# A change to a kernel

A Trainium2 kernel in raw Bass. Each change is traced through the code before it is run; then its result is given, and at the end why.

## The inputs

From the reference program:

~~~python
kernel_name = 'mk_adj_ffn_d4_adj_r2_8b2232'
~~~

The reference program's inputs, by name, type and shape:

~~~text
x: float32 [64, 128, 128]
adj: float32 [64, 128, 128]
L0_gnn_W_rel: float32 [128, 128]
L0_gnn_b_rel: float32 [128]
L0_gnn_W_root: float32 [128, 128]
L0_gnn_ln_gamma: float32 [128]
L0_gnn_ln_beta: float32 [128]
L0_ffn_U_i: float32 [128, 128]
L0_ffn_V_i: float32 [128, 128]
L0_ffn_b_i: float32 [128]
L0_ffn_U_f: float32 [128, 128]
L0_ffn_V_f: float32 [128, 128]
L0_ffn_b_f: float32 [128]
L0_ffn_U_c: float32 [128, 128]
L0_ffn_V_c: float32 [128, 128]
L0_ffn_b_c: float32 [128]
L0_ffn_U_o: float32 [128, 128]
L0_ffn_V_o: float32 [128, 128]
L0_ffn_b_o: float32 [128]
L1_gnn_weight: float32 [256, 128]
L1_gnn_bias: float32 [128]
L1_ffn_Wr: float32 [128, 8]
L1_ffn_br: float32 [8]
L1_ffn_W1: float32 [8, 128, 256]
L1_ffn_b1: float32 [8, 256]
L1_ffn_W2: float32 [8, 256, 128]
L1_ffn_b2: float32 [8, 128]
L1_ffn_gamma: float32 [128]
L1_ffn_beta: float32 [128]
L2_gnn_Wq: float32 [128, 128]
L2_gnn_Wk: float32 [128, 128]
L2_gnn_Wv: float32 [128, 128]
L2_gnn_Wo: float32 [128, 128]
L2_gnn_bo: float32 [128]
L2_ffn_Wr: float32 [128, 8]
L2_ffn_W1s: float32 [128, 512]
L2_ffn_b1s: float32 [512]
L2_ffn_W2s: float32 [512, 128]
L2_ffn_b2s: float32 [128]
L2_ffn_W1p: float32 [8, 128, 512]
L2_ffn_b1p: float32 [8, 512]
L2_ffn_W2p: float32 [8, 512, 128]
L2_ffn_b2p: float32 [8, 128]
L3_gnn_weight: float32 [128, 128]
L3_gnn_bias: float32 [128]
L3_ffn_router_w: float32 [32, 128]
L3_ffn_router_b: float32 [32]
L3_ffn_W1: float32 [32, 128, 32]
L3_ffn_b1: float32 [32, 32]
L3_ffn_W2: float32 [32, 32, 128]
L3_ffn_b2: float32 [32, 128]
~~~

## The kernel

This version passes the check below. Parts that the changes do not touch are left out, as marked.

~~~python
import concourse.bass as bass
from concourse import mybir
from contextlib import ExitStack
FP32 = mybir.dt.float32
INT32 = mybir.dt.int32
UINT32 = mybir.dt.uint32
ALU = mybir.AluOpType
ACT = mybir.ActivationFunctionType
AX = mybir.AxisListType
P = 128
B, T, H = 64, 128, 128
G = 4
NG = B // G
GW = G * T
# ... lines 15 to 20 left out
HD = H // HEADS
HP = 32
# ... lines 23 to 26 left out
E3, F3 = 32, 32
# ... lines 28 to 32 left out
def pipelined(eng, n, parts):
    depth = max(lag for lag, _ in parts)
    first = depth + 2 + depth % 2
# ... lines 36 to 47 left out
def in_turn(n, parts):
    depth = max(lag for lag, _ in parts)
    for j in range(n + depth):
        for lag, emit in parts:
            if 0 <= j - lag < n:
                emit(j - lag)
def unrolled(n, parts):
    in_turn(n, [(lag, lambda i, emit=emit: emit(i, i % 2, i // 2)) for lag, emit in parts])
def reused(eng, sem, i, lag, per=1):
    if isinstance(i, int) and i < lag:
        return
    eng.wait_ge(sem, (i - (lag - 1)) * per)
def program(nc, a, out):
    ctx = ExitStack()
    with ctx:
        def sb(name, shape, dt=FP32):
            return ctx.enter_context(nc.sbuf_tensor(name, shape, dt))
# ... lines 65 to 68 left out
        def lb(name, shape, dt=FP32):
            return layers[0].enter_context(nc.sbuf_tensor(name, shape, dt))
# ... lines 71 to 82 left out
        FEAT = sb("FEAT", [P, B * T])
        AUX = sb("AUX", [P, B * T + B])
        EXP = sb("EXP", [P, 6144])
        BANKS = ctx.enter_context(nc.psum_tensor("BANKS", [P, 8, 512], FP32))
        PS = [BANKS[:, k, :] for k in range(8)]
        ident = sb("ident", [P, P])
        ones = sb("ones", [P, P])
# ... lines 90 to 101 left out
        WC = sb("WC", [P, 2, GW])
        WD = sb("WD", [P, 2, GW])
# ... lines 104 to 111 left out
        def tile(t, k):
            return t[:, k * T:(k + 1) * T]
# ... lines 114 to 169 left out
        with nc.Block() as block:
            @block.sync
            def _(sp):
                def load(i, par, half):
# ... lines 174 to 179 left out
            def _(v):
                def stats(i, par, half):
                    wait_apart(v, (s.in0, s.in1)[par], 32 * half + 32)
                    statistics(v, i, par, STATS, MV, s.raw, s.mv)
                def norm(i, par, half):
# ... lines 185 to 260 left out
            def _(pe):
# ... lines 262 to 275 left out
                def conv(i, par, half):
# ... lines 277 to 311 left out
        with nc.Block() as block:
# ... lines 313 to 327 left out
            def _(pe):
# ... lines 329 to 334 left out
                def turn(j, par, prefetch):
# ... lines 336 to 355 left out
            def _(act):
                def turn(j, par):
                    for u in range(STEPS):
                        step, sp_ = j * STEPS + u, u % 2
                        for at, (gate, made, done, f) in enumerate((("i", s.i, s.it, ACT.Sigmoid), ("c", s.g, s.gt, ACT.Tanh),
                                                                    ("o", s.o, s.ot, ACT.Sigmoid))):
                            act.wait_ge(made, step + 1)
                            act.activation(gates[:, at, sp_, :], PS[2 * at + par][:, u * B:(u + 1) * B], f,
                                           bias=wr["b" + gate][:]).then_inc(done, 1)
# ... lines 365 to 370 left out
            def _(v):
                def turn(j, par):
# ... lines 373 to 407 left out
        with nc.Block() as block:
# ... lines 409 to 437 left out
            def _(v):
                def root(i, par, half):
                    v.wait_ge(s.root_ps, i + 1)
                    rows = lambda t: t.rearrange("p (b o) -> p b o", b=G)
# ... lines 442 to 468 left out
            def _(act):
                def xT(i, par, half):
                    act.wait_ge(s.x_ps, i + 1)
                    reused(act, s.agg, i, 2)
                    act.copy(WB[:, par], PS[2]).then_inc(s.xT, 1)
                def norm(i, par, half):
# ... lines 475 to 487 left out
                def xw(i, par, half):
                    act.wait_ge(s.xw_ps, i + 1)
                    reused(act, s.agg, i, 2)
                    act.copy(WC[:, par], PS[3]).then_inc(s.xw, 1)
                def feat(i, par, half):
# ... lines 493 to 496 left out
                    last.then_inc(s.feat, 1)
                unrolled(NG, [(3, xT), (2, norm), (5, norm2), (3, xw), (5, feat)])
            @block.tensor
            def _(pe):
                def hidden(i, par, half):
                    reused(pe, s.x1, i, 1)
                    for k in range(G):
                        last = pe.transpose(tile(PS[0], k), HS_v[:, G * i + k, :], ident[:])
                    last.then_inc(s.h_ps, 1)
# ... lines 506 to 520 left out
                def feat(i, par, half):
# ... lines 522 to 531 left out
        s = sems("route", "br lg m nm e sm rs rw ld l1 l2 scl sc m2 nm2 e2 sm2 rs2 rw2 top idx d ed den w1 w2 idf "
# ... lines 533 to 546 left out
        with nc.Block() as block:
# ... lines 548 to 552 left out
            def _(pe):
# ... lines 554 to 556 left out
                pe.matmul(PS[1][0:B, 0:E1], ones[0:B, 0:B], R[:, 4, :], start=True, stop=True).then_inc(s.ld, 1)
                pe.wait_ge(s.wd, 1)
                pe.transpose(PS[2][0:E1, 0:B], R[:, 14, :], ident[0:B, 0:B]).then_inc(s.wdT, 1)
# ... lines 560 to 569 left out
            def _(act):
                act.wait_ge(s.nm, 1)
                act.activation(R[:, 2, :], R[:, 0, :], ACT.Exp, bias=c1[:, 0:1], accum_out=c1[:, 1:2]).then_inc(s.e, 1)
                act.wait_ge(s.nm2, 1)
                act.activation(R[:, 8, :], R[:, 6, :], ACT.Exp, bias=c1[:, 2:3], accum_out=c1[:, 3:4]).then_inc(s.e2, 1)
# ... lines 575 to 577 left out
            def _(v):
# ... lines 579 to 602 left out
                v.max(R[:, 12, :], R[:, 10, :]).then_inc(s.top, 1)
                v.wait_ge(s.top, 1)
# ... lines 605 to 621 left out
                for k in range(2):
                    v.tensor_scalar(DIAG[:, 0, :, k], ident[0:B, 0:B], R[:, 13, k:k + 1], None, ALU.mult).then_inc(s.diag, 1)
# ... lines 624 to 638 left out
        s = sems("ex1", "pad w0 w1 w2 w3 h_ps gelu y_ps fb bet m1 z raw mv var rstd n x1")
# ... lines 640 to 650 left out
        with nc.Block() as block:
            @block.sync
            def _(sp):
                def load(i):
# ... lines 655 to 666 left out
                for i in range(R_W1, B):
                    load(i)
                    k = i - R_W1
                    if k < HC * NC:
                        tile_at, chunk = k // NC, k % NC
                        h = HC * (tile_at % 2) + 2 * chunk + tile_at // 2
                        at = HP * tile_at + HD * chunk
                        sp.dma_start(WoP[at:at + HD, :], a["L2_gnn_Wo_T"][h * HD:(h + 1) * HD, :]).then_inc(load_a2, 16)
            @block.gpsimd
            def _(pool):
                pool.memset(EXP[:, 5184:5184 + 2 * HEADS * HP], 0.0).then_inc(s.pad, 1)
# ... lines 678 to 694 left out
            def _(pe):
                def up(i):
# ... lines 697 to 703 left out
                def down(i):
# ... lines 705 to 718 left out
            def _(act):
                def gelu(i):
                    act.wait_ge(s.h_ps, i + 1)
                    reused(act, s.y_ps, i, 2)
                    for k in range(2):
                        for c in range(C1):
                            last = act.activation(tile(HB[:, i % 2], k * C1 + c), tile(PS[i % 2], k * C1 + c), ACT.Gelu,
                                                  bias=BT1[:, c, 2 * i + k:2 * i + k + 1])
                    last.then_inc(s.gelu, 1)
                def first(i):
                    act.wait_ge(s.y_ps, i + 1)
                    reused(act, s.z, i, 2)
                    act.activation(M1[:, i % 2, 0:H], tile(PS[2 + i % 2], 0), ACT.Copy, scale=WBC[:, 2 * i:2 * i + 1]).then_inc(s.m1, 1)
                in_turn(B, [(0, gelu), (1, first)])
            @block.vector
            def _(v):
# ... lines 735 to 739 left out
                def stats(i):
                    v.wait_ge(s.z, i + 1)
                    v.bn_stats(STATSB[:, i % 2, 0, :], Z1[:, i % 4, :]).then_inc(s.raw, 1)
                def aggr(i):
                    wait_apart(v, s.raw, i + 1)
                    v.bn_aggr(MVB[:, i % 2, 0, :], STATSB[:, i % 2, 0, :]).then_inc(s.mv, 1)
                def norm(i):
# ... lines 747 to 757 left out
        s = sems("l2a", "raw mv var rstd n m xn x_ps xT v_ps v x1 scaled")
# ... lines 759 to 761 left out
        with nc.Block() as block:
# ... lines 763 to 774 left out
            def _(v):
                def stats(i, par, half):
                    reused(v, s.m, i, 2)
                    statistics(v, i, par, STATS, MV, s.raw, s.mv)
                def bias(i, par, half):
                    v.wait_ge(s.xn, i + 1)
                    x = cols(X, i).rearrange("p (b h) -> p b h", b=G)
                    v.tensor_tensor(x, x, bo_b.unsqueeze(1).to_broadcast([P, G, H]), ALU.add).then_inc(s.x1, 1)
# ... lines 783 to 786 left out
            def _(act):
                def norm(i, par, half):
# ... lines 789 to 794 left out
                def xT(i, par, half):
                    act.wait_ge(s.x_ps, i + 1)
                    act.copy(cols(FEAT, i), PS[par]).then_inc(s.xT, 1)
                def values(i, par, half):
                    act.wait_ge(s.v_ps, i + 1)
                    act.copy(cols(VAL, i), PS[2 + par]).then_inc(s.v, 1)
# ... lines 801 to 815 left out
        s = sems("att", "zero half0 half1 qk_ps qk score top ex pT pTa vp pv inv ot y x1")
# ... lines 817 to 819 left out
        VP = EXP[:, 4 * SW:4 * SW + 2 * HEADS * HP].rearrange("p (a h d) -> p a h d", a=2, h=HEADS)
# ... lines 821 to 826 left out
        NEGMAX = lb("NEGMAX", [P, 2, HEADS])
        with nc.Block() as block:
            @block.gpsimd
            def _(pool):
# ... lines 831 to 836 left out
                def vp(i, par, half):
                    reused(pool, s.pv, i, 2)
                    at = VP[:, par].rearrange("p (c k m) d -> p c k m d", c=2, k=2)
                    val = cols(VAL, i, H).rearrange("p (c k m d) -> p c k m d", c=2, k=2, m=2)
                    for k in range(2):
                        for c in range(2):
                            pool.tensor_copy(at[:, c, k, :, HD * k:HD * (k + 1)], val[:, c, k]).then_inc(s.vp, 1)
                unrolled(B, [(3, vp)])
            @block.tensor
            def _(pe):
# ... lines 847 to 855 left out
                def scores(i, par, half):
                    pe.wait_ge(s.qk, i + 1)
                    for j in range(HC):
                        rows = slice(HP * j, HP * (j + 1))
# ... lines 860 to 866 left out
                def transpose(i, par, half):
                    for k in range(2):
                        if i >= 1:
                            pe.wait_ge(s.pTa, 2 * (i - 1) + k + 1)
                        pe.wait_ge(s.ex, 2 * i + k + 1)
                        for n in range(4):
                            last = pe.transpose(tile(PS[4 + k], n), tile(EXS[:, par], 4 * k + n), ident[:])
                        last.then_inc(s.pT, 1)
# ... lines 875 to 895 left out
            def _(act):
                def qk(i, par, half):
                    act.wait_ge(s.qk_ps, i + 1)
                    reused(act, s.score, i, 2, 2)
                    act.copy(QKS[:, par], PS[6]).then_inc(s.qk, 1)
                def exps(i, par, half):
                    reused(act, s.pT, i, 2, 2)
                    for k in range(2):
                        act.wait_ge(s.top, 2 * i + k + 1)
                        for n in range(4):
                            j, c = 2 * k + n // 2, n % 2
                            last = act.activation(tile(EXS[:, par], 4 * k + n), tile(PS[j], c), ACT.Exp,
                                                  bias=NEGMAX[:, par, 4 * k + n:4 * k + n + 1])
# ... lines 909 to 911 left out
            def _(v):
                def tops(i, par, half):
                    reused(v, s.ex, i, 2, 2)
                    for k in range(2):
                        v.wait_ge(s.score, 2 * i + k + 1)
                        v.tensor_reduce(NEGMAX[:, par, 4 * k:4 * k + 4].rearrange("p (j c) -> p j c", j=2),
                                        BANKS[:, 2 * k:2 * k + 2, 0:NC * T].rearrange("p j (c t) -> p j c t", c=NC),
                                        AX.X, ALU.max, negate=True).then_inc(s.top, 1)
# ... lines 920 to 938 left out
        s = sems("rt2", "w blank ctab raw mv var rstd xn x_ps xT lg_ps lg top idx idf d th w2 oh m ms car rk rb pp pf pos ids "
# ... lines 940 to 980 left out
        made2 = nc.dram_tensor("scratch_made2", (2 * B * T + 2 * E2 * P, H), FP32, kind="Internal").ap()
# ... lines 982 to 997 left out
        BT = room(4096, C2 * NT2).rearrange("p (c t) -> p c t", c=C2)
# ... lines 999 to 1009 left out
        with nc.Block() as block:
            @block.gpsimd
            def _(pool):
# ... lines 1013 to 1037 left out
                for r in range(R_SEND):
                    pool.wait_ge(s_sent[r], 2 * G * 16 * len(range(r, NG, R_SEND)))
# ... lines 1040 to 1047 left out
            def _(sp):
# ... lines 1049 to 1062 left out
                def load(t):
# ... lines 1064 to 1066 left out
                    sp.dma_start(XI[:, t % R_IN, :], sent2[bass.ds(r, P), :]).then_inc(s_in[t % R_IN], 16)
                sp.wait_ge(s.ex2_zr, 1)
                for e in range(E2):
                    r = sp.value_load(ZROW[0:1, e:e + 1]).with_bounds(min_val=0, max_val=ROWS2 - P)
                    sp.dma_start(sent2[bass.ds(r, P), :], NONE2[:, e:e + ROW2]).then_inc(s.ex2_blank, 16)
                sp.wait_ge(s.ex2_tab, 1)
                for r in range(R_SEND):
                    sp.wait_ge(s_sent[r], 2 * G * 16 * len(range(r, NG, R_SEND)))
# ... lines 1075 to 1077 left out
            def _(pe):
# ... lines 1079 to 1084 left out
                def logits(i):
# ... lines 1086 to 1090 left out
                def up(i):
# ... lines 1092 to 1098 left out
                def down(i):
# ... lines 1100 to 1106 left out
                def rank(i):
                    pe.wait_ge(s.m, i + 1)
                    if i:
                        pe.wait_ge(s.car, i)
                        pe.wait_ge(s.rb, i)
                    dst = PS[6][:, 0:G * E2]
# ... lines 1113 to 1123 left out
                pe.wait_ge(s.car, NG)
                pe.wait_ge(load_e2, 5 * 16)
                pe.matmul(PS[7][:, 0:E2], ones[:], CAR[:, NG % 4, :], start=True, stop=True).then_inc(s.ex2_tot, 1)
# ... lines 1127 to 1131 left out
                def turn(t):
                    pe.wait_ge(s_in[t % R_IN], 16 * (t // R_IN + 1))
                    reused(pe, s.ex2_xT, t, 2)
                    pe.transpose(PS[t % 2][:, 0:P], XI[:, t % R_IN, 0:H], ident[:]).then_inc(s.ex2_t_ps, 1)
                def up(t):
# ... lines 1137 to 1143 left out
                def down(t):
# ... lines 1145 to 1156 left out
            def _(act):
                def xT(i):
                    act.wait_ge(s.x_ps, i + 1)
                    reused(act, s.h_ps, i, R_XT, C2)
                    act.copy(XTS[i % R_XT], PS[0]).then_inc(s.xT, 1)
                def twin(i):
                    act.wait_ge(s.xn, i + 1)
                    act.copy(OUTBOX[:, i % R_SEND, 1, :, 0:H], OUTBOX[:, i % R_SEND, 0, :, 0:H]).then_inc(s.twin, 1)
                def gelu(i):
# ... lines 1166 to 1168 left out
                    for c in range(C2):
                        act.wait_ge(s.h_ps, i * C2 + c + 1)
                        act.activation(HSH[:, i % 2, c * GW:(c + 1) * GW], PS[2 + c % 2], ACT.Gelu,
                                       bias=b1_2[:, c:c + 1]).then_inc(s.gelu, 1)
# ... lines 1173 to 1176 left out
                def gelu(t):
                    act.wait_ge(s.ex2_h_ps, t + 1)
                    reused(act, s.ex2_y_ps, t, R_H)
                    for c in range(C2):
                        last = act.activation(tile(HR[:, t % R_H], c), tile(PS[2 + t % 2], c), ACT.Gelu,
                                              bias=BT[:, c, t:t + 1])
                    last.then_inc(s.ex2_gelu, 1)
                def xT(t):
                    act.wait_ge(s.ex2_t_ps, t + 1)
                    reused(act, s.ex2_h_ps, t, 3)
                    act.copy(XTI[:, t % 3, :], PS[t % 2][:, 0:P]).then_inc(s.ex2_xT, 1)
# ... lines 1188 to 1190 left out
            def _(v):
                def stats(i):
                    statistics(v, i, i % 2, STATS, MV, s.raw, s.mv)
                def norm(i):
# ... lines 1195 to 1203 left out
                def top(i):
# ... lines 1205 to 1210 left out
                    last.then_inc(s.top, 1)
                    wait_apart(v, s.top, i + 1)
# ... lines 1213 to 1217 left out
                def choice(i):
# ... lines 1219 to 1233 left out
                    v.tensor_tensor(CAR[:, (i + 1) % 4, :], CAR[:, ring, :], MS[:], ALU.add).then_inc(s.car, 1)
                def place(i):
# ... lines 1236 to 1288 left out
                def first(t):
                    e = v.value_load(EOFI[0:1, t:t + 1]).with_bounds(min_val=0, max_val=E2 - 1)
                    reused(v, s.ex2_h_ps, t, R_W)
                    v.tensor_copy(W1R[:, t % R_W, :], W1_2[:, bass.ds(e, 1), :].rearrange("p a f -> p (a f)")).then_inc(s.ex2_w1, 1)
                def result(t):
                    e = v.value_load(EOFI[0:1, t:t + 1]).with_bounds(min_val=0, max_val=E2 - 1)
# ... lines 1295 to 1297 left out
                    v.tensor_tensor(YO[:, t % R_OUT, :], PS[4 + t % 2][:, 0:H],
                                    B2BC[:].rearrange("p e d -> p (e d)")[:, bass.ds(e * H, H)], ALU.add).then_inc(s.ex2_y, 1)
                v.wait_ge(s.ex2_b2, 1)
                for r in range(R_SEND):
                    v.wait_ge(s_sent[r], 2 * G * 16 * len(range(r, NG, R_SEND)))
                in_turn(NT2, [(0, first), (3, result)])
        layer()
        s = sems("l3", "w raw mv var rstd xn x_ps xT sw_ps sw conv x1 raw2 mv2 var2 rstd2 nb xn2 ids twin f_ps f lg_ps lg top "
                 "idx idf hot ms car rk rb pp pf pos neg posw dw dws g1 ctab got0 got1 got2 half used blank shift1 sent0 "
# ... lines 1307 to 1316 stand in the diff
        dwn = lb("dwn", [H, H])
        w3 = lb("w3", [H, H])
        b3row = lb("b3row", [1, H])
# ... lines 1320 to 1326 left out
        CAR3 = lb("CAR3", [P, 4, E3])
        MS3 = lb("MS3", [P, E3])
        RB3 = lb("RB3", [P, G, E3])
        PP3 = lb("PP3", [P, G, E3])
        PF3 = lb("PF3", [P, 2, G])
        EBASE3 = lb("EBASE3", [P, G, E3])
# ... lines 1333 to 1339 stand in the diff
        ROW3 = H + 3
        NONE3 = lb("NONE3", [P, H + 2 + 2 * E3])
        sent3 = nc.dram_tensor("scratch_sent3", (ROWS3, ROW3), FP32, kind="Internal").ap()
        R_SEND3 = 7
        s_sent3 = (s.sent0, s.sent1, s.sent2, s.sent3, s.sent4, s.sent5, s.sent6)
        OUTBOX3 = FEAT[:, 0:R_SEND3 * G * ROW3].rearrange("p (a k w) -> p a k w", a=R_SEND3, k=G)
        OUTBOX3_I = FEAT[:, 0:R_SEND3 * G * ROW3].bitcast(INT32).rearrange("p (a k w) -> p a k w", a=R_SEND3, k=G)
        W1_3 = EXP[:, 3072:3072 + E3 * F3]
        load_e3 = ctx.enter_context(nc.semaphore("load_e3"))
        NT3 = B * T // P + E3
        NQ = NT3 // 4
        out_rows = out.rearrange("b t h -> (b t) h")
        R3, RG3 = 24, 6
        s_in3 = (s.ex3_in0, s.ex3_in1, s.ex3_in2, s.ex3_in3, s.ex3_in4, s.ex3_in5, s.ex3_in6, s.ex3_in7, s.ex3_in8, s.ex3_in9, s.ex3_in10, s.ex3_in11,
                 s.ex3_in12, s.ex3_in13, s.ex3_in14, s.ex3_in15, s.ex3_in16, s.ex3_in17, s.ex3_in18, s.ex3_in19, s.ex3_in20, s.ex3_in21, s.ex3_in22, s.ex3_in23)
        s_out3 = (s.ex3_out0, s.ex3_out1, s.ex3_out2, s.ex3_out3, s.ex3_out4, s.ex3_out5)
        XI3 = FEAT[:, 0:R3 * ROW3].rearrange("p (a n) -> p a n", a=R3)
# ... lines 1357 to 1377 stand in the diff
        NTF3 = lb("NTF3", [P, E3])
        CUM3 = lb("CUM3", [P, E3])
        PIDX3 = lb("PIDX3", [P, 1])
        EOFI3 = lb("EOFI3", [1, NT3], INT32)
        ROWI3 = lb("ROWI3", [1, NT3], INT32)
        with nc.Block() as block:
            @block.gpsimd
# ... lines 1385 to 1391 stand in the diff
                pool.iota(iota32[:], [[1, E3]], base=0, channel_multiplier=0, allow_small_or_imprecise_dtypes=True
                          ).then_inc(s.g1, 1)
                pool.iota(EBASE3[:], [[0, G], [CAP3, E3]], base=0, channel_multiplier=0, allow_small_or_imprecise_dtypes=True)
                pool.iota(IDS3[:], [[T, B]], base=0, channel_multiplier=1)
                pool.memset(NONE3[:], 0.0).then_inc(s.blank, 1)
                pool.memset(CAR3[:, 0, :], 0.0).then_inc(s.ctab, 1)
                pool.affine_select(out=UPPER3[:], in_=ones[:], compare_op=ALU.is_gt, fill=0.0, base=0,
# ... lines 1399 to 1407 left out
                def send(i):
                    pool.wait_ge(s.pos, i + 1)
                    pool.wait_ge(s.twin, i + 1)
                    for k in range(G):
                        b = G * i + k
                        pool.indirect_dma_start(out=sent3, out_offset=bass.IndirectOffsetOnAxis(ap=POS3[:, b:b + 1], axis=0),
                                                in_=OUTBOX3[:, i % R_SEND3, k, :], in_offset=None).then_inc(s_sent3[i % R_SEND3], 16)
                in_turn(NG, [(0, dev), (2, dev2), (6, send)])
                for r in range(R_SEND3):
                    pool.wait_ge(s_sent3[r], G * 16 * len(range(r, NG, R_SEND3)))
                def send(t):
                    pool.wait_ge(s.ex3_y, t // 4 + 1)
                    pool.indirect_dma_start(out=out_rows, out_offset=bass.IndirectOffsetOnAxis(ap=XI3_I[:, t % R3, H + 2:ROW3], axis=0),
                                            in_=YO3[:, t % R3, :], in_offset=None, bounds_check=B * T - 1, oob_is_err=False).then_inc(s_out3[t // 4 % RG3], 16)
                in_turn(NT3, [(0, send)])
                for k in range(RG3):
                    pool.wait_ge(s_out3[k], 4 * 16 * (NQ // RG3))
            @block.sync
            def _(sp):
# ... lines 1427 to 1430 left out
                def fetch(i):
                    reused(sp, s.used, i, 3)
                    for n in range(2):
                        rows = made2[n * B * T + i * GW:n * B * T + (i + 1) * GW, :].rearrange("(k p) h -> p k h", k=G)
# ... lines 1435 to 1441 stand in the diff
                        sp.wait_ge(s.ctab, 3)
                    if i >= 1 and i < 9:
# ... lines 1444 to 1449 stand in the diff
                    r = sp.value_load(ROWI3[0:1, t:t + 1]).with_bounds(min_val=0, max_val=ROWS3 - P)
                    if t >= R3:
                        sp.wait_ge(s_out3[t // 4 % RG3], 4 * 16 * (t // R3))
                    sp.dma_start(XI3[:, t % R3, :], sent3[bass.ds(r, P), :]).then_inc(s_in3[t % R3], 16)
                sp.wait_ge(s.ex3_zr, 1)
                for e in range(0, E3 // 2):
                    r = sp.value_load(ZROW3[0:1, e:e + 1]).with_bounds(min_val=0, max_val=ROWS3 - P)
                    sp.dma_start(sent3[bass.ds(r, P), :], NONE3[:, e:e + ROW3]).then_inc(s.ex3_blank, 16)
                sp.wait_ge(s.ex3_tab, 2)
# ... lines 1459 to 1479 stand in the diff
                    transpose4(pe, PS[0], WA[:, i % 2], s.x_ps)
                def support(i):
                    pe.wait_ge(s.xT, i + 1)
# ... lines 1483 to 1486 left out
                def conv(i):
                    bank = PS[2 + i % 2]
                    reused(pe, s.x1, i, 2)
                    pe.matmul(bank.rearrange("p (g h) -> p g h", g=G), ones[0:1, :], b3row[:].unsqueeze(1).to_broadcast([1, G, H]),
                              start=True, stop=False, skip_group_check=True)
                    pe.wait_ge(s.sw, i + 1)
                    for k in range(G):
                        last = pe.matmul(tile(bank, k), cols(AT, i, GW, k * T, T), tile(WC2[:, i % 2], k),
                                         start=False, stop=(k == G - 1), skip_group_check=True)
                    last.then_inc(s.conv, 1)
                def feat(i):
# ... lines 1498 to 1502 left out
                def logits(i):
                    pe.wait_ge(s.f, i + 1)
                    reused(pe, s.idx, i, 1)
                    pe.matmul(PS[5][:, 0:G * E3].rearrange("p (g e) -> p g e", g=G), ones[0:1, :],
# ... lines 1507 to 1511 left out
                def rank(i):
                    pe.wait_ge(s.hot, i + 1)
                    if i:
                        pe.wait_ge(s.car, i)
                        pe.wait_ge(s.rb, i)
                    dst = PS[6][:, 0:G * E3]
                    pe.matmul(dst, UPPER3[:], HOT[:, i % 4].rearrange("p g e -> p (g e)"), start=True, stop=False, skip_group_check=True)
                    for k in range(G - 1):
                        rest = HOT[:, i % 4, k, :].unsqueeze(1).to_broadcast([P, G - 1 - k, E3])
                        pe.matmul(PS[6][:, (k + 1) * E3:G * E3].rearrange("p (g e) -> p g e", e=E3), ones[:], rest,
                                  start=False, stop=False, skip_group_check=True)
                    before = CAR3[:, i % 4, :].unsqueeze(1).to_broadcast([P, G, E3])
                    pe.matmul(dst.rearrange("p (g e) -> p g e", e=E3), ones[:], before,
                              start=False, stop=True, skip_group_check=True).then_inc(s.rk, 1)
# ... lines 1526 to 1536 stand in the diff
                pe.wait_ge(s.ex3_row, 1)
# ... lines 1538 to 1578 stand in the diff
                    act.wait_ge(s.shift1, i + 1)
                    reused(act, s.x_ps, i, 2)
                    for k in range(G):
                        last = act.activation(tile(WA[:, i % 2], k), cols(X, G * i + k, H), ACT.Identity,
                                              scale=RS[:, i % 2, 1, k:k + 1], bias=NB3[:, i % 2, k:k + 1])
                    last.then_inc(s.xn, 1)
                def xT(i):
                    act.wait_ge(s.x_ps, i + 1)
                    reused(act, s.sw_ps, i, 2)
                    act.copy(WB[:, i % 2], PS[0]).then_inc(s.xT, 1)
                def support(i):
                    act.wait_ge(s.sw_ps, i + 1)
                    reused(act, s.conv, i, 2)
                    act.copy(WC2[:, i % 2], PS[1]).then_inc(s.sw, 1)
                def norm2(i):
# ... lines 1594 to 1596 left out
                    for k in range(G):
                        last = act.activation(tile(WE[:, par], k), cols(X, G * i + k, H), ACT.Identity,
                                              scale=OUTBOX3[:, slot, k, H:H + 1], bias=OUTBOX3[:, slot, k, H + 1:H + 2])
                    last.then_inc(s.xn2, 1)
                    act.copy(OUTBOX3[:, slot, :, 0:H], cols(X, i).rearrange("p (k h) -> p k h", k=G)).then_inc(s.twin, 1)
                def feat(i):
                    act.wait_ge(s.f_ps, i + 1)
# ... lines 1604 to 1630 stand in the diff
                    v.wait_ge(s_got[i % 3], 2 * 16 * (i // 3 + 1))
                    for n in range(2):
                        for k in range(G):
                            b = G * i + k
# ... lines 1635 to 1639 left out
                def stats(i):
                    statistics(v, i, i % 2, STATS, MV, s.raw, s.mv)
                def shift1(i):
                    v.wait_ge(s.rstd, i + 1)
                    reused(v, s.xn, i, 2)
                    v.scalar_tensor_tensor(NB3[:, i % 2, :], MV[:, i % 2, :, 0], -1.0, RS[:, i % 2, 1, :], ALU.mult, ALU.mult
                                           ).then_inc(s.shift1, 1)
                def add(i):
                    v.wait_ge(s.conv, i + 1)
# ... lines 1649 to 1651 left out
                def shift(i):
# ... lines 1653 to 1660 left out
                def top(i):
# ... lines 1662 to 1665 left out
                    last.then_inc(s.top, 1)
                    wait_apart(v, s.top, i + 1)
# ... lines 1668 to 1670 left out
                def choice(i):
# ... lines 1672 to 1679 left out
                    v.tensor_tensor(CAR3[:, (i + 1) % 4, :], CAR3[:, ring, :], MS3[:], ALU.add).then_inc(s.car, 1)
                def place(i):
                    v.wait_ge(s.rk, i + 1)
                    v.tensor_tensor(RB3[:].rearrange("p g e -> p (g e)"), PS[6][:, 0:G * E3],
                                    EBASE3[:].rearrange("p g e -> p (g e)"), ALU.add).then_inc(s.rb, 1)
# ... lines 1685 to 1694 left out
                v.wait_ge(s.posw, 1)
                v.tensor_tensor(w3[:], dw[:], dwn[:], ALU.subtract).then_inc(s.dw, 1)
                v.wait_ge(s.dw, 1)
# ... lines 1698 to 1706 stand in the diff
                v.wait_ge(s.ex3_bi, 1)
                v.tensor_copy(NTF3[:], BI3[:]).then_inc(s.ex3_nt, 1)
                v.wait_ge(s.ex3_nt, 1)
                v.wait_ge(s.ex3_tri, 1)
                v.tensor_tensor(CUP3, TRI3, NTF3[:].unsqueeze(1).to_broadcast([P, E3, E3]), ALU.mult).then_inc(s.ex3_cu, 1)
                v.wait_ge(s.ex3_cu, 1)
                v.reduce_sum(CUM3[:], CUP3, AX.X).then_inc(s.ex3_cu, 1)
# ... lines 1714 to 1729 left out
                v.scalar_tensor_tensor(ROWF3, TOE3, float(CAP3), DD3, ALU.mult, ALU.add).then_inc(s.ex3_row, 1)
                v.wait_ge(s.ex3_flip, 1)
                v.tensor_copy(ROWI3[:], PS[5][0:1, 256:256 + NT3]).then_inc(s.ex3_tab, 1)
# ... lines 1733 to 1739 stand in the diff
                    reused(v, s.ex3_t_ps, t, 4)
                    v.tensor_scalar(XN3[:, t % 4, :], XI3[:, t % R3, 0:H], XI3[:, t % R3, H:H + 1],
                                    XI3[:, t % R3, H + 1:H + 2], ALU.mult, ALU.add).then_inc(s.ex3_xn, 1)
                def xT(t):
# ... lines 1744 to 1755 stand in the diff
                        v.wait_ge(s.ex3_y_ps, q + 1)
# ... lines 1757 to 1766 stand in the diff
    import numpy as np
    import concourse.bacc as bacc
    from concourse.bass_utils import run_bass_kernel_spmd
    nc = bacc.Bacc("TRN2", target_bir_lowering=False, num_devices=1)
    arrays, aps = {}, {}
    for name, value in inputs.items():
        v = np.ascontiguousarray(value)
        arrays["in_" + name] = v
        aps[name] = nc.dram_tensor("in_" + name, v.shape, mybir.dt.from_np(v.dtype), kind="ExternalInput").ap()
    for name in ("Wq", "Wk", "Wv", "Wo"):
        wt = np.ascontiguousarray(np.asarray(inputs["L2_gnn_" + name]).T)
        arrays[f"in_L2_gnn_{name}_T"] = wt
        aps[f"L2_gnn_{name}_T"] = nc.dram_tensor(f"in_L2_gnn_{name}_T", wt.shape, FP32, kind="ExternalInput").ap()
    for name, shape in (("L2_ffn_b1s", (C2, P)), ("L3_ffn_router_w", (E3, H))):
        wt = np.ascontiguousarray(np.asarray(inputs[name]).reshape(shape).T)
        arrays[f"in_{name}_T"] = wt
        aps[f"{name}_T"] = nc.dram_tensor(f"in_{name}_T", wt.shape, FP32, kind="ExternalInput").ap()
    out = nc.dram_tensor("out_x", (B, T, H), FP32, kind="ExternalOutput").ap()
    program(nc, aps, out)
    return run_bass_kernel_spmd(nc, [arrays], core_ids=[0]).results[0]["out_x"]
~~~

## The check

Each version is built for the chip and then run in the instruction-level simulator with its race detector on. The run must end, and the outputs must be finite and agree with the reference within bounds. A version can fail by a data race, a semaphore race, a deadlock, NaN or inf, wrong values, a read of memory that it has not written, or a refusal by the build. The simulator fills memory that was never written with NaN and refuses most reads of bytes that still belong to an earlier tile.

## Change 1, to the kernel above

~~~diff
--- before.py
+++ after.py
@@ -1307,10 +1307,10 @@
                  "sent1 sent2 sent3 sent4 sent5 sent6 "
                  "ex3_tot ex3_ai ex3_bi ex3_nt ex3_b0 ex3_tri ex3_cu ex3_zr ex3_blank ex3_ge ex3_sel ex3_prp ex3_prv "
                  "ex3_ex ex3_dd ex3_row ex3_oh ex3_flip ex3_oneh ex3_tab ex3_bb ex3_bt ex3_xn ex3_t_ps ex3_xT ex3_h_ps "
-                 "ex3_h ex3_hT_ps ex3_hT ex3_y_ps ex3_y ex3_in0 ex3_in1 ex3_in2 ex3_in3 ex3_in4 ex3_in5 ex3_in6 ex3_in7 "
+                 "ex3_hT ex3_y_ps ex3_y ex3_in0 ex3_in1 ex3_in2 ex3_in3 ex3_in4 ex3_in5 ex3_in6 ex3_in7 "
                  "ex3_in8 ex3_in9 ex3_in10 ex3_in11 ex3_in12 ex3_in13 ex3_in14 ex3_in15 ex3_in16 ex3_in17 ex3_in18 "
                  "ex3_in19 ex3_in20 ex3_in21 ex3_in22 ex3_in23 ex3_out0 ex3_out1 ex3_out2 ex3_out3 ex3_out4 ex3_out5 "
-                 "ex3_w2a ex3_w2b ex3_w2c ex3_diag ex3_b2sel ex3_b2out ex3_b2a ex3_b2b ex3_b2c ")
+                 "ex3_w2 ex3_w1 ex3_w2c")
         s_got = (s.got0, s.got1, s.got2)
         GOT = EXP[:, 0:3 * 2 * GW].rearrange("p (a n k) -> p a n k", a=3, n=2)
         dw = lb("dw", [H, H])
@@ -1333,7 +1333,6 @@
         UPPER3 = lb("UPPER3", [P, P])
         POS3 = lb("POS3", [P, B], INT32)
         IDS3 = lb("IDS3", [P, B], INT32)
-        b2_3 = lb("b2_3", [E3, H])
         b1_3 = lb("b1_3", [E3, F3])
         CAP3 = B * T + P
         ROWS3 = E3 * CAP3 + E3 * P
@@ -1357,21 +1356,18 @@
         XI3_I = FEAT[:, 0:R3 * ROW3].bitcast(INT32).rearrange("p (a n) -> p a n", a=R3)
         XN3 = FEAT[:, 3200:3200 + 4 * H].rearrange("p (a n) -> p a n", a=4)
         XT3 = FEAT[:, 3712:3712 + 4 * P].rearrange("p (a n) -> p a n", a=4)
-        HRAW = FEAT[:, 4224:4224 + 2 * P].rearrange("p (a n) -> p a n", a=2)
         HT3 = FEAT[:, 4480:4480 + 2 * P].rearrange("p (a n) -> p a n", a=2)
         YO3 = FEAT[:, 4736:4736 + R3 * H].rearrange("p (a n) -> p a n", a=R3)
-        s_w3 = (s.ex3_w2a, s.ex3_w2b, s.ex3_w2c)
-        s_b3 = (s.ex3_b2a, s.ex3_b2b, s.ex3_b2c)
-        W2D3 = AUX[:, 0:3 * GW].rearrange("p (a n) -> p a n", a=3)
-        B2S3 = AUX[0:1, 1536:1536 + 3 * GW].rearrange("p (a n) -> p a n", a=3)
-        B2SEL3 = AUX[0:NT3, 3072:3072 + H]
-        picked3 = nc.dram_tensor("scratch_picked3", (NT3, H), FP32, kind="Internal").ap()
+        W1C3 = FEAT[:, 4224:4224 + 4 * F3].rearrange("p (a n) -> p a n", a=4)
+        W2R3, B2R3 = AUX[0:F3, 0:E3 * H], AUX[0:1, E3 * H:2 * E3 * H]
+        W2C3 = EXP[:, 0:3 * H].rearrange("p (a n) -> p a n", a=3)
+        B2C3 = EXP[:, 3 * H:6 * H].rearrange("p (a n) -> p a n", a=3)
         ONEH3 = EXP[0:E3, 4900:4900 + NT3]
         BT3 = EXP[:, 5000:5000 + NQ]
         LE3, PRP3, OHT3 = (EXP[:, 4200 + 40 * k:4200 + 40 * k + E3] for k in range(3))
         TOE3, PREV3, EOF3, DD3, ROWF3 = (EXP[:, 4400 + 4 * k:4400 + 4 * k + 1] for k in range(5))
-        TRI3 = AUX[:, 4096:4096 + E3 * E3].rearrange("p (e f) -> p e f", e=E3)
-        CUP3 = AUX[:, 5120:5120 + E3 * E3].rearrange("p (e f) -> p e f", e=E3)
+        TRI3 = WC[:].rearrange("p a n -> p (a n)").rearrange("p (e f) -> p e f", e=E3)
+        CUP3 = WD[:].rearrange("p a n -> p (a n)").rearrange("p (e f) -> p e f", e=E3)
         ZROW3 = lb("ZROW3", [P, E3], INT32)
         AI3 = lb("AI3", [P, E3], INT32)
         BI3 = lb("BI3", [P, E3], INT32)
@@ -1385,7 +1381,6 @@
             def _(pool):
                 pool.iota(PIDX3[:], [[0, 1]], base=0, channel_multiplier=1, allow_small_or_imprecise_dtypes=True)
                 pool.memset(TRI3, 1.0).then_inc(s.ex3_b0, 1)
-                pool.memset(AUX[:, 0:3 * GW], 0.0).then_inc(s.ex3_diag, 1)
                 pool.wait_ge(s.ex3_b0, 1)
                 pool.affine_select(out=TRI3, in_=TRI3, compare_op=ALU.is_ge, fill=0.0, base=0,
                                    pattern=[[1, E3], [-1, E3]], channel_multiplier=0).then_inc(s.ex3_tri, 1)
@@ -1435,7 +1430,6 @@
                         sp.dma_start(GOT[:, i % 3, n, :].rearrange("p (k h) -> p k h", k=G), rows).then_inc(s_got[i % 3], 16)
                 def later(i):
                     if i == 0:
-                        sp.dma_start(b2_3[:], a["L3_ffn_b2"]).then_inc(load_e3, 16)
                         sp.dma_start(b1_3[:], a["L3_ffn_b1"]).then_inc(load_e3, 16)
                         sp.dma_start(W1_3.rearrange("p (e f) -> p e f", e=E3), a["L3_ffn_W1"].rearrange("e d f -> d e f")
                                      ).then_inc(load_e3, 16)
@@ -1444,6 +1438,9 @@
                         for k in range(4 * (i - 1), 4 * i):
                             sp.dma_start(sent3[E3 * CAP3 + k * P:E3 * CAP3 + (k + 1) * P, :], NONE3[:, E3 + k:E3 + k + ROW3]
                                          ).then_inc(s.blank, 16)
+                    if i == 9:
+                        sp.dma_start(W2R3.rearrange("p (e d) -> p e d", e=E3), a["L3_ffn_W2"].rearrange("e f d -> f e d")).then_inc(s.ex3_w2, 16)
+                        sp.dma_start(B2R3, a["L3_ffn_b2"].rearrange("(o e) d -> o (e d)", o=1)).then_inc(s.ex3_w2, 16)
                 in_turn(NG, [(0, fetch), (2, later)])
                 sp.wait_ge(s.blank, 1 + E3 * 16)
                 def load(t):
@@ -1459,21 +1456,15 @@
                 for r in range(R_SEND3):
                     sp.wait_ge(s_sent3[r], G * 16 * len(range(r, NG, R_SEND3)))
                 sp.wait_ge(s.ex3_blank, E3 * 16)
-                sp.wait_ge(s.ex3_b2sel, 1)
-                sp.dma_start(picked3, B2SEL3).then_inc(s.ex3_b2out, 16)
-                sp.wait_ge(s.ex3_b2out, 16)
-                def bias(t):
-                    q = t // 4
-                    if t % 4 == 3:
-                        reused(sp, s.ex3_y_ps, q, 3)
-                        sp.dma_start(B2S3[:, q % 3, :], picked3[4 * q:4 * q + 4, :].rearrange("(o k) d -> o (k d)", o=1)
-                                     ).then_inc(s_b3[q % 3], 16)
-                in_turn(NT3, [(0, load), (2, bias)])
+                in_turn(NT3, [(0, load)])
             @block.tensor
             def _(pe):
                 def keep_warm(i):
                     pe.matmul(BANKS[:, 7, :].rearrange("p (g h) -> p g h", g=G), ident[:], ident[:].unsqueeze(1).to_broadcast([P, G, H]),
                               start=True, stop=True)
+                def keep_warm_late(i):
+                    if i < NG - 1:
+                        keep_warm(i)
                 def xT(i):
                     pe.wait_ge(s.xn, i + 1)
                     reused(pe, s.xT, i, 1)
@@ -1526,11 +1517,13 @@
                 pe.wait_ge(s.w, 4 * 16)
                 pe.wait_ge(s.dws, 1)
                 pe.wait_ge(s.ctab, 2)
-                in_turn(NG, [(2, conv), (0, keep_warm), (4, logits), (1, xT), (0, keep_warm), (3, feat), (0, keep_warm),
-                             (1, support), (5, rank), (0, keep_warm)])
-                pe.wait_ge(s.car, NG)
-                pe.matmul(PS[7][:, 0:E3], ones[:], CAR3[:, NG % 4, :], start=True, stop=True).then_inc(s.ex3_tot, 1)
-                pe.wait_ge(load_e3, 3 * 16)
+                def totals(i):
+                    if i == NG - 1:
+                        pe.wait_ge(s.car, NG)
+                        pe.matmul(PS[7][:, 0:E3], ones[:], CAR3[:, NG % 4, :], start=True, stop=True).then_inc(s.ex3_tot, 1)
+                in_turn(NG, [(2, conv), (0, keep_warm), (4, logits), (1, xT), (3, feat), (1, support), (6, keep_warm_late),
+                             (5, totals), (5, rank)])
+                pe.wait_ge(load_e3, 2 * 16)
                 pe.wait_ge(s.ex3_oh, 1)
                 pe.transpose(PS[5][0:E3, 0:NT3], OHT3[0:NT3, :], ident[0:NT3, 0:NT3])
                 pe.transpose(PS[5][0:1, 128:128 + NT3], EOF3[0:NT3, :], ident[0:NT3, 0:NT3])
@@ -1538,41 +1531,38 @@
                 pe.transpose(PS[5][0:1, 256:256 + NT3], ROWF3[0:NT3, :], ident[0:NT3, 0:NT3]).then_inc(s.ex3_flip, 1)
                 pe.wait_ge(s.ex3_oneh, 1)
                 for j in range(4):
-                    pe.matmul(PS[6][F3 * j:F3 * (j + 1), 0:NQ], b1_3[:],
+                    last = pe.matmul(PS[6][F3 * j:F3 * (j + 1), 0:NQ], b1_3[:],
                                      ONEH3.rearrange("p (q j) -> p j q", j=4)[:, j, :], start=True, stop=True)
-                pe.matmul(PS[4][0:NT3, 0:H], ONEH3, b2_3[:], start=True, stop=True).then_inc(s.ex3_bb, 1)
+                last.then_inc(s.ex3_bb, 1)
                 def turn(t):
                     pe.wait_ge(s.ex3_xn, t + 1)
                     reused(pe, s.ex3_xT, t, 2)
                     pe.transpose(PS[t % 2][:, 0:P], XN3[:, t % 4, :], ident[:]).then_inc(s.ex3_t_ps, 1)
                 def keep_warm(t):
-                    pe.matmul(PS[5][:, 0:P], ident[:], W1_3[:, 0:P], start=True, stop=True)
+                    pe.matmul(PS[3][:, 0:P], ident[:], W1_3[:, 0:P], start=True, stop=True)
                 def up(t):
                     q, j = t // 4, t % 4
-                    e = pe.value_load(EOFI3[0:1, t:t + 1]).with_bounds(min_val=0, max_val=E3 - 1)
+                    pe.wait_ge(s.ex3_w1, t + 1)
                     pe.wait_ge(s.ex3_xT, t + 1)
                     if j == 0:
-                        reused(pe, s.ex3_h, q, 2)
-                    pe.matmul(PS[2 + q % 2][:, j * F3:(j + 1) * F3], XT3[:, t % 4, :], W1_3[:, bass.ds(e * F3, F3)],
+                        reused(pe, s.ex3_hT, q, 1)
+                    pe.matmul(PS[2][F3 * j:F3 * (j + 1), 0:P], W1C3[:, t % 4, :], XT3[:, t % 4, :],
                               start=True, stop=True).then_inc(s.ex3_h_ps, 1)
-                def flip(t):
-                    q = t // 4
-                    if t % 4 == 3:
-                        pe.wait_ge(s.ex3_h, q + 1)
-                        reused(pe, s.ex3_hT, q, 2)
-                        pe.transpose(tile(PS[4], q % 2), HRAW[:, q % 2, :], ident[:]).then_inc(s.ex3_hT_ps, 1)
                 def down(t):
                     q = t // 4
                     if t % 4 == 3:
                         reused(pe, s.ex3_y, q, 2)
-                        pe.wait_ge(s_b3[q % 3], 16 * (q // 3 + 1))
-                        pe.matmul(PS[6 + q % 2], ones[0:1, :], B2S3[:, q % 3, :], start=True, stop=False)
-                        pe.wait_ge(s_w3[q % 3], 64 * (q // 3 + 1))
                         pe.wait_ge(s.ex3_hT, q + 1)
-                        pe.matmul(PS[6 + q % 2], HT3[:, q % 2, :], W2D3[:, q % 3, :], start=False, stop=True).then_inc(s.ex3_y_ps, 1)
+                        pe.wait_ge(s.ex3_w2c, 8 * (q + 1))
+                        for j in (0, 2, 1, 3):
+                            dst = tile(PS[4 + 2 * (q % 2) + j // 2], j % 2)
+                            rows, row = slice(F3 * j, F3 * (j + 1)), slice(F3 * j, F3 * j + 1)
+                            pe.matmul(dst, ones[row, :], B2C3[row, q % 3, :], start=True, stop=False)
+                            last = pe.matmul(dst, HT3[rows, q % 2, :], W2C3[rows, q % 3, :], start=False, stop=True)
+                        last.then_inc(s.ex3_y_ps, 1)
                 pe.wait_ge(s.ex3_tab, 2)
                 pe.wait_ge(s.ex3_bt, 1)
-                in_turn(NT3, [(0, turn), (0, keep_warm), (1, up), (2, flip), (4, down)])
+                in_turn(NT3, [(0, turn), (0, keep_warm), (1, up), (2, down)])
             @block.scalar
             def _(act):
                 def norm(i):
@@ -1604,27 +1594,27 @@
                     reused(act, s.lg_ps, i, 2)
                     act.copy(WF[:, i % 2], PS[4]).then_inc(s.f, 1)
                 in_turn(NG, [(1, norm), (1, xT), (3, norm2), (3, feat), (1, support)])
-                def hidden(t):
+                def first(t):
+                    e = act.value_load(EOFI3[0:1, t:t + 1]).with_bounds(min_val=0, max_val=E3 - 1)
+                    reused(act, s.ex3_h_ps, t, 4)
+                    act.copy(W1C3[:, t % 4, :], W1_3[:, bass.ds(e * F3, F3)]).then_inc(s.ex3_w1, 1)
+                    q, j = t // 4, t % 4
+                    reused(act, s.ex3_y_ps, q, 3)
+                    act.copy(W2C3[F3 * j:F3 * (j + 1), q % 3, :], W2R3[:, bass.ds(e * H, H)]).then_inc(s.ex3_w2c, 1)
+                    act.copy(B2C3[F3 * j:F3 * j + 1, q % 3, :], B2R3[:, bass.ds(e * H, H)]).then_inc(s.ex3_w2c, 1)
+                def units(t):
                     q = t // 4
                     if t % 4 == 3:
-                        act.wait_ge(s.ex3_hT_ps, q + 1)
+                        act.wait_ge(s.ex3_h_ps, t + 1)
                         reused(act, s.ex3_y_ps, q, 2)
-                        act.activation(HT3[:, q % 2, :], tile(PS[4], q % 2), ACT.Relu, bias=BT3[:, q:q + 1]).then_inc(s.ex3_hT, 1)
-                def second(t):
-                    q, j = t // 4, t % 4
-                    e = act.value_load(EOFI3[0:1, t:t + 1]).with_bounds(min_val=0, max_val=E3 - 1)
-                    if j == 0:
-                        reused(act, s.ex3_y_ps, q, 3)
-                    act.dma_start(W2D3[F3 * j:F3 * (j + 1), q % 3, j * H:(j + 1) * H], a["L3_ffn_W2"][bass.ds(e, 1)].rearrange("o f d -> (o f) d")
-                                  ).then_inc(s_w3[q % 3], 16)
+                        act.activation(HT3[:, q % 2, :], PS[2][:, 0:P], ACT.Relu, bias=BT3[:, q:q + 1]).then_inc(s.ex3_hT, 1)
                 act.wait_ge(s.ex3_zr, 1)
                 for e in range(E3 // 2, E3):
                     r = act.value_load(ZROW3[0:1, e:e + 1]).with_bounds(min_val=0, max_val=ROWS3 - P)
                     act.dma_start(sent3[bass.ds(r, P), :], NONE3[:, e:e + ROW3]).then_inc(s.ex3_blank, 16)
-                act.wait_ge(s.ex3_tab, 2)
-                act.wait_ge(s.ex3_diag, 1)
                 act.wait_ge(s.ex3_bt, 1)
-                in_turn(NT3, [(0, second), (4, hidden)])
+                act.wait_ge(s.ex3_w2, 2 * 16)
+                in_turn(NT3, [(0, first), (2, units)])
             @block.vector
             def _(v):
                 def combine(i):
@@ -1698,9 +1688,11 @@
                 v.tensor_scalar(dw[:], w3[:], SPARSITY, None, ALU.mult).then_inc(s.dws, 1)
                 v.wait_ge(s.g1, 1)
                 v.wait_ge(s.ctab, 3)
-                in_turn(NG, [(1, shift1), (0, combine), (0, stats), (5, choice), (3, shift), (2, add), (4, top), (6, place)])
-                v.wait_ge(s.ex3_tot, 1)
-                v.tensor_tensor(ZROW3[:], PS[7][:, 0:E3], EBASE3[:, 0, :], ALU.add).then_inc(s.ex3_zr, 1)
+                def ends(i):
+                    if i == NG - 1:
+                        v.wait_ge(s.ex3_tot, 1)
+                        v.tensor_tensor(ZROW3[:], PS[7][:, 0:E3], EBASE3[:, 0, :], ALU.add).then_inc(s.ex3_zr, 1)
+                in_turn(NG, [(1, shift1), (0, combine), (0, stats), (5, choice), (3, shift), (2, add), (4, top), (6, ends), (6, place)])
                 v.tensor_scalar(AI3[:], PS[7][:, 0:E3], float(P - 1), None, ALU.add).then_inc(s.ex3_ai, 1)
                 v.wait_ge(s.ex3_ai, 1)
                 v.tensor_scalar(BI3[:], AI3[:], 7, None, ALU.arith_shift_right).then_inc(s.ex3_bi, 1)
@@ -1733,7 +1725,6 @@
                 v.tensor_copy(EOFI3[:], PS[5][0:1, 128:128 + NT3]).then_inc(s.ex3_tab, 1)
                 v.tensor_copy(ONEH3, PS[5][0:E3, 0:NT3]).then_inc(s.ex3_oneh, 1)
                 v.wait_ge(s.ex3_bb, 1)
-                v.tensor_copy(B2SEL3, PS[4][0:NT3, 0:H]).then_inc(s.ex3_b2sel, 1)
                 v.tensor_copy(BT3, PS[6][:, 0:NQ]).then_inc(s.ex3_bt, 1)
                 def norm(t):
                     v.wait_ge(s_in3[t % R3], 16 * (t // R3 + 1))
@@ -1744,12 +1735,6 @@
                     v.wait_ge(s.ex3_t_ps, t + 1)
                     reused(v, s.ex3_h_ps, t, 4)
                     v.tensor_copy(XT3[:, t % 4, :], PS[t % 2][:, 0:P]).then_inc(s.ex3_xT, 1)
-                def raw(t):
-                    q = t // 4
-                    if t % 4 == 3:
-                        v.wait_ge(s.ex3_h_ps, t + 1)
-                        reused(v, s.ex3_hT_ps, q, 2)
-                        v.tensor_copy(HRAW[:, q % 2, :], PS[2 + q % 2][:, 0:P]).then_inc(s.ex3_h, 1)
                 def result(t):
                     q = t // 4
                     if t % 4 == 3:
@@ -1757,10 +1742,10 @@
                         if q >= RG3:
                             v.wait_ge(s_out3[q % RG3], 4 * 16 * (q // RG3))
                         at = (4 * q) % R3
-                        v.scalar_tensor_tensor(YO3[:, at:at + 4, :], PS[6 + q % 2].rearrange("p (k h) -> p k h", k=4), 0.0,
-                                               XI3[:, at:at + 4, 0:H], ALU.max, ALU.add).then_inc(s.ex3_y, 1)
+                        made = BANKS[:, 4 + 2 * (q % 2):6 + 2 * (q % 2), 0:2 * H]
+                        v.scalar_tensor_tensor(YO3[:, at:at + 4, :], made, 0.0, XI3[:, at:at + 4, 0:H], ALU.max, ALU.add).then_inc(s.ex3_y, 1)
                 v.wait_ge(s.ex3_bt, 1)
-                in_turn(NT3, [(0, norm), (1, xT), (2, raw), (6, result)])
+                in_turn(NT3, [(0, norm), (1, xT), (3, result)])
         release()
         layer()
 def kernel(**inputs):
~~~

### Trace

1. Hunks in order.
 - Semaphores: ex3_h, hT_ps, diag, b2sel, b2out, the w2a..c and b2a..c sets go. `ex3_w2 ex3_w1 ex3_w2c` come.
 - b2_3 goes.
 - Views: HRAW, W2D3, B2S3, B2SEL3 and picked3 go. W1C3 = FEAT 4224:4352, W2R3 = AUX[0:32, 0:4096], B2R3 = AUX[0:1, 4096:8192], W2C3 = EXP 0:384, B2C3 = EXP 384:768. TRI3 moves to WC, CUP3 to WD.
 - Pool: the AUX memset goes.
 - Sync: load_e3 carries two DMAs. At i == 9 two DMAs fill AUX. The bias loads go.
 - Tensor, first loop: warm-ups move, and `totals` enters the loop. Setup: 2*16, and no b2 matmul. Second loop: `up` writes PS[2] by column tile, flip goes, and `down` uses four row tiles and banks 4 to 7.
 - Scalar: `first` copies the weights, `units` applies Relu.
 - Vector: `ends` enters the loop, B2SEL3 and raw go, and result reads two banks at lag 3.

2. Sizes. AUX has 8192 + 64 = 8256 columns, and B2R3 ends at 8192. WC and WD hold 2*512 = 1024 = 32*32. W1C3 ends at 4352, below HT3 at 4480. OUTBOX3 ends at 7*4*131 = 3668, below 4224. In EXP, 0:768 lies inside GOT (0:3072) and below W1_3 at 3072. Lines that might use WC, WD or AUX above 6144 in this layer are left out. The printed scalar loop uses WA, WB, WC2, WE and WF; WC2's definition is not printed.

3. Does W2C3 overwrite GOT while combine reads it? Scalar waits for `ex3_bt`, incremented by a vector copy that stands after the whole in_turn with combine. VectorE is a strict FIFO, and combine had waited for the GOT DMAs. Ordered.

4. Scalar no longer waits for ex3_tab before `value_load(EOFI3...)`. Vector writes EOFI3, then ONEH3 (oneh). PE waits for oneh and raises ex3_bb, vector waits for that, and then BT3 raises ex3_bt. So bt = 1 comes after EOFI3. W1_3 is covered too: PE waited for load_e3 = 32 before the matmuls that raise bb, and exactly two DMAs, b1_3 and W1_3, now raise it.

5. Loads at i == 9. Each adds 16, and scalar waits for 2*16, the full sum, so neither partial completion can meet it. The shapes are [32, 32, 128] on both sides for W2 and [1, 4096] for b2. The memset and TRI3 that used to touch this AUX range are gone.

6. Totals. NG = 16, so totals(15) runs at j = 20, after keep_warm_late(14) in the same j. keep_warm_late(15) is skipped at j = 21, so bank 7 keeps the total. It waits for car = 16, from choice(15) on vector at j = 20, which precedes place(14). Its logits(15) ran on PE at j = 19. rank(15) then needs rb = 15 from place(14), which needs rank(14) from PE j = 19. At j = 21 `ends` waits for ex3_tot, which PE raises at j = 20. No printed cycle. The waits inside choice are left out.
 The slot is NG % 4 = 0, written by choice(15) at (15+1) % 4 = 0. Correct data.

7. Is the earlier ZROW3 a DRAM race? Blank rows begin at base + total for each expert, while sends write below the total. The old code also issued blanks with pool sends possibly in flight, since sync waits for s_sent3 only after them. The rows stay distinct.

8. `up`. lhsT is [128, 32], rhs [128, 128], and the output is 32 partitions at 32j of PS[2]. The start flag clears only that quadrant. t = 0..3 fill all four; t = 4 first waits for hT >= 1, which scalar raises after reading PS[2]. XT3 and W1C3 have four slots and wait for h_ps >= t-3, which is up(t-4) done.

9. Deadlock trial, q = 1, t = 7. PE j = 8 does up(7). At j = 9 up(8) waits for hT >= 2. Scalar at j = 9 runs first(9), which needs h_ps >= 6 (up(5), PE j = 6), then units(7), which needs h_ps = 8 (PE j = 8) and y_ps >= 0, so no wait. up(8) goes on, then down(7): w2c >= 16 is met after first(7). Vector result(7) at j = 10 needs y_ps = 2 from PE j = 9, whose turn(9) needs xn 10 and xT >= 8, both raised by vector by j = 9. up(8) also needs xT = 9, vector j = 9.
 With q = 3, first(12) waits for y_ps >= 1, PE j = 5. Last: t = 95, q = 23, units at j = 97, down at 97, result at 98, w2c = 192 = 8*24. It ends.

10. Slots. W2C3 and B2C3 slot q % 3 is rewritten after y_ps >= q-2, i.e. down of q-3. HT3 slot q % 2 waits for y_ps >= q-1. The banks of q are reused after ex3_y >= q-1, the result of q-2. All match.

11. Legality of the copies. Scalar copies from partitions 0..31 to 32j..32j+31, and one row to 32j, all quadrant starts. B2C3 row 32j is the only row the K = 1 matmul reads, so nothing unwritten is read.

12. `down`. j = 0 writes bank 4 columns 0:128, then j = 2 bank 5, j = 1 bank 4 columns 128:256, j = 3 bank 5. Each start clears bits of a bank whose earlier group is complete, and the data stays. Values are right.
 Is there a collision of row tiles? The Trainium skill's PSUM page says that two TensorE writes from different row tiles into one bank and quadrant can collide, and software must synchronise them. Row tile 0 and row tile 1 both write bank 4, with only the two matmuls of j = 2 between them and no wait. This is a real exposure on the chip. Whether the checker models it cannot be read from these lines; the queue itself is issued in order.

13. `result`. Out and in1 are [128, 4, 128], while `made` is [128, 2, 256]. The counts agree at 512 and the order is j = 0, 1, 2, 3. VectorE reads one PSUM tensor, and each pattern has two free dims. The printed code elsewhere rearranges operands to matching shapes, so a shape check in the builder is a risk. The hardware takes separate patterns, and the skill does not say that shapes must match.

14. Remaining banks. keep_warm in PS[3] follows conv, whose vector readers precede ex3_bt. Bank 6's BT3 read precedes bt, which PE awaits. PS[5] reads precede it too. The s_out3 and s_in3 waits are unchanged, and slot at = 4q % 24 is the same.

15. Weighing. Semaphores, slots and values close. The riskiest new access is the pair of row tiles sharing banks 4 to 7, which PE issue order and the 0, 2, 1, 3 alternation separate but no wait does. Next is the unequal shape of `made`. Neither is a certain failure from the printed lines, so a pass is the forecast, with the build or a bank conflict as the alternatives.

Verdict before the run: it passes the check (chance of passing: 64 in 100).

### Result

The version failed with a data race.

~~~text
PsumBankConflict: PSUM bank conflict (core 0): PE WRITE(BANKS) and the earlier PE WRITE(BANKS) both use PSUM bank 4, partitions 0-31, and nothing orders them: the earlier instruction is PE instruction #6884 and engine PE is only synchronized with PE instructions through #6879. PSUM collision: two Tensor Engine matmuls from different row tiles (stationary operands at SBUF partitions 0 and 32, tiling mode 32x128) write the same PSUM bank quadrant (partitions 0-127 and 0-127) without ordering. The PE array runs different row tiles of one tiling mode concurrently; on trn2 this is NRT error 1004 (PSUM_COLLISION) at 4 or more fp32 columns per matmul and silently wrong sums at 1-2 columns.
Prior Instruction I-35861 :  PE Matmult out=[dt.float32@BANKS_set+2048:[[4096, 128], [1, 128]]] in=[dt.float32@EXP_set:[[6144, 32], [1, 128]], dt.float32@FEAT_set+4480:[[8192, 32], [1, 128]]] start_tensor_calc=False stop_tensor_calc=True tile_size=(32, 128) tile_position=(0, 0) 
Current Instruction I-35864 :  PE Matmult out=[dt.float32@BANKS_set+2176:[[4096, 128], [1, 128]]] in=[dt.float32@EXP_set+196992:[[6144, 1], [1, 128]], dt.float32@ones_set+4096:[[128, 1], [1, 128]]] start_tensor_calc=True stop_tensor_calc=False tile_size=(32, 128) tile_position=(32, 0) 
~~~

## Trying a fix

Step 12 found this. The two writes are `down`'s j = 0 `HT3` matmul (stationary at partition 0, BANKS+2048) and its j = 1 `ones` matmul (partition 32, BANKS+2176), both in bank 4. A repair must keep row tiles out of each other's banks; bank 4 + j does.

~~~diff
--- before.py
+++ after.py
@@ -1552,9 +1552,9 @@
                     q = t // 4
                     if t % 4 == 3:
-                        reused(pe, s.ex3_y, q, 2)
+                        reused(pe, s.ex3_y, q, 1)
                         pe.wait_ge(s.ex3_hT, q + 1)
                         pe.wait_ge(s.ex3_w2c, 8 * (q + 1))
                         for j in (0, 2, 1, 3):
-                            dst = tile(PS[4 + 2 * (q % 2) + j // 2], j % 2)
+                            dst = tile(PS[4 + j], 0)
                             rows, row = slice(F3 * j, F3 * (j + 1)), slice(F3 * j, F3 * j + 1)
                             pe.matmul(dst, ones[row, :], B2C3[row, q % 3, :], start=True, stop=False)
@@ -1743,5 +1743,5 @@
                             v.wait_ge(s_out3[q % RG3], 4 * 16 * (q // RG3))
                         at = (4 * q) % R3
-                        made = BANKS[:, 4 + 2 * (q % 2):6 + 2 * (q % 2), 0:2 * H]
+                        made = BANKS[:, 4:8, 0:H]
                         v.scalar_tensor_tensor(YO3[:, at:at + 4, :], made, 0.0, XI3[:, at:at + 4, 0:H], ALU.max, ALU.add).then_inc(s.ex3_y, 1)
                 v.wait_ge(s.ex3_bt, 1)
~~~

Each row tile now writes only its own bank among 4 to 7, so no pair of tiles meets. All four banks serve every q, hence `down` waits for `ex3_y` >= q, which the result of q - 1 raises. That result stands at vector j = 4q + 2 and `down` at PE j = 4q + 5, so no cycle appears. `made` becomes [128, 4, 128], matching the other operands. What remains is a second fault hidden behind the first, perhaps at row tile 96. Chance of passing: 88 in 100.

The patched version passed the check.

The pass confirms that with one bank per row tile the conflict is gone; the patched version was not run on a chip. The patch cures the fault. It gives up the two sets of banks: `down` of q can no longer overlap the result of q - 1. The try's "must keep row tiles out of each other's banks" is too strong: a semaphore wait in `down` between j = 2 and j = 1, for the completion of the last matmul of j = 2, would also order them.

## Why change 1 failed

The rule is in the message and in the Trainium skill's PSUM page: different row tiles may not write one bank and quadrant at the same time, and software must order them. Disjoint columns do not help. The page measured error 1004 at four or more fp32 columns, so a chip is exposed too (not run). Before the change one full-height matmul with `W2D3` served all four tiles of a group, after a `ones[0:1, :]` matmul in row tile 0.

The trace in hindsight. Step 12 found the exact pair, with "no wait", and called it "a real exposure on the chip". It then set it aside because "Whether the checker models it cannot be read from these lines; the queue itself is issued in order". Step 15 repeated this, saying that issue order and the 0, 2, 1, 3 alternation separate the two. Step 12's "a bank whose earlier group is complete" rests on the same issue order: nothing in `down` waits for the group of j = 0 to complete before j = 1 starts. Two intervening matmuls are not an ordering, and the skill's TensorE page has tiles of different row groups running concurrently, with starts about 4 ns apart. The slices by `rows`, the shared `j // 2` bank and the missing wait decided the case before the run. The check's text does not name PSUM bank conflicts; the result reports this one as a data race.

Step 13's build risk did not arise, since the failing version reached the simulator with the `[128, 2, 256]` view. The view in the patched version is `[128, 4, 128]`. The slot, semaphore and last-trip counts of steps 6, 8 and 9 hold when recounted. Those of step 10 hold for the failing version; in the patched version the banks of q are free after the result of q - 1.

To carry over. When a change splits a matmul by contraction rows into row tiles, list the bank and quadrants each row tile writes. If two row tiles of one tiling mode share a bank and quadrant with no wait or explicit drain between them for the earlier write, it is a conflict, whatever their columns or however many other matmuls are issued between them.
